# A change to a kernel

A Trainium2 kernel in raw Bass. Each change is traced through the code before it is run; then its result is given, and at the end why.

## The inputs

The reference program's inputs, by name, type and shape:

~~~text
L0_attn_x: float32 [4, 512, 256]
L0_attn_pre_norm_w: float32 [256]
L0_attn_w_a: float32 [256, 256]
L0_attn_w_i: float32 [256, 256]
L0_attn_w_v: float32 [256, 256]
L0_attn_out_proj_w: float32 [256, 256]
L0_attn_decay_bias: float32 [256]
L0_attn_ffn_norm_w: float32 [256]
L0_attn_w_gate_up: float32 [256, 2048]
L0_attn_w_down: float32 [1024, 256]
L0_ffn_w_router: float32 [256, 8]
L0_ffn_w_fc: float32 [8, 256, 256]
L0_ffn_w_proj: float32 [8, 256, 256]
~~~

## The kernel

This version passes the check below. Parts that the changes do not touch are left out, as marked.

~~~python
import concourse.bass as bass
from concourse import mybir
from contextlib import ExitStack
ALU = mybir.AluOpType
ACT = mybir.ActivationFunctionType
F32 = mybir.dt.float32
F32R = mybir.dt.float32r
F16 = mybir.dt.float16
BF16 = mybir.dt.bfloat16
I32 = mybir.dt.int32
U32 = mybir.dt.uint32
AX = mybir.AxisListType
P = 128
SCAN = 64
LN_EPS = 1e-5
RMS_EPS = 1e-6
DECAY_MIN = 1e-10
GAIN_MIN = 1e-4
LOW = -3.0e38
KB = 1024
class Chain:
    def __init__(self, eng, sem):
        self.eng, self.sem, self.n = eng, sem, 0
    def step(self, ins):
        ins.then_inc(self.sem, 1)
        self.n += 1
        self.eng.wait_ge(self.sem, self.n)
def recurrent_moe_block(nc, x, pre_norm_w, w_a, w_i, w_v, out_proj_w, decay_bias, ffn_norm_w,
                        w_gate_up, w_down, w_router, w_fc, w_proj, out):
    B, S, D = x.shape
    E = w_router.shape[1]
    FF = w_down.shape[0]
    K = D // P
    J = S // P
    T = B * J
    M = FF // P
    TOP = 2
    XG = 4
    YB = 4
    N = T * P
    ROW = D + E
    NB = (TOP * T * P - E) // P + E
# ... lines 43 to 45 left out
    xh_dram = nc.dram_tensor("xh_dram", [N + P, ROW], F32, kind="Internal").ap()
    xh_t = xh_dram[0:N, 0:D].rearrange("(b j p) d -> b p j d", p=P, j=J)
    acc_dram = [nc.dram_tensor(f"acc{u}_dram", [N + P, D], F32, kind="Internal").ap() for u in range(2)]
    acc_t = [a[0:N].rearrange("(b j p) d -> b p j d", p=P, j=J) for a in acc_dram]
    with ExitStack() as ctx:
        def sem(name):
            return ctx.enter_context(nc.semaphore(name))
        ROOM = 212000
        arena = ctx.enter_context(nc.sbuf_tensor("arena", [P, ROOM // 4], F32))
        ORIGIN = nc.sbuf_base - ROOM
        top = [0]
        def room(size):
            at = top[0]
            top[0] = (at + size + 31) // 32 * 32
            assert top[0] <= ROOM, top[0]
            return at
        SIZE = {F32: 4, F32R: 4, F16: 2, BF16: 2, I32: 4, U32: 4}
        def put(name, shape, dt=F32, at=None):
            size = SIZE[dt]
            for n in shape[1:]:
                size *= n
            at = room(size) if at is None else at
            return nc.alloc_sbuf_tensor_at(name, shape, dt, offset=ORIGIN + at)
        smalls = put("smalls", [P, 3 * K])
        PRE_W, FFN_W, BIAS = 0, K, 2 * K
        ident, ones = put("ident", [P, P]), put("ones", [P, P])
        before, ones_bf = put("before", [P, P], BF16), put("ones_bf", [P, P], BF16)
# ... lines 73 to 82 left out
        stats, mv = put("stats", [P, T, 6]), put("mv", [P, T, 2])
        tv, rn1, nb1, negm = put("tv", [P, T]), put("rn1", [P, T]), put("nb1", [P, T]), put("negm", [P, T])
# ... lines 85 to 92 left out
        def halves(name, shape, hi, lo):
            return put(name + "_hi", shape, F32R, hi), put(name + "_lo", shape, F32R, lo), put(name + "_raw", shape, F32, lo)
# ... lines 95 to 103 left out
        Waiv = halves("Waiv", [P, K, 3 * D], Waiv_at, Waiv_at + 6 * KB)
# ... lines 105 to 111 left out
        X = [put(f"X{b}", [P, J, D]) for b in range(B)]
        h2T_at = [room(8 * KB), slot_at[1]]
        hT = [(put(f"hT{c}_hi", [P, K, S], F32R, at), put(f"hT{c}_lo", [P, K, S], F32R, at + 4 * KB))
              for c, at in enumerate((Wpj_hi_at, h2T_at[0], Wpj_hi_at + 8 * KB, Wpj_hi_at))]
# ... lines 116 to 131 left out
        def small(name, shape, dt=F32):
            size = SIZE[dt]
            for n in shape[1:]:
                size *= n
            at = over[0]
            over[0] = (at + size + 31) // 32 * 32
            return put(name, shape, dt, at)
# ... lines 139 to 142 left out
        both = small("both", [P, E, T], BF16)
# ... lines 144 to 164 left out
        ps = ctx.enter_context(nc.psum_tensor("ps", [P, 8, 512], F32))
# ... lines 166 to 170 left out
        w_half, w_first_lo, neg_ready = sem("w_half"), sem("w_first_lo"), sem("neg_ready")
        w_hi, w_lo, w_minus, we_lo = (sem("w_hi"), sem("w_lo"), sem("w_minus"), sem("we_lo"))
        dve_chain, pool_chain = sem("dve_chain"), sem("pool_chain")
        var_ready, rstd_ready = sem("var_ready"), sem("rstd_ready")
        xh_ready, xh_half = [sem(f"xh_ready{b}") for b in range(B)], sem("xh_half")
        xh_stored = [sem(f"xh_stored{b}") for b in range(B)]
        xT_done, hT_hi, hT_split, wr_hi, wr_split = sem("xT_done"), sem("hT_hi"), sem("hT_split"), sem("wr_hi"), sem("wr_split")
        logit_done, logit_copied = sem("logit_done"), sem("logit_copied")
        tables_ready, q_ready = sem("tables_ready"), sem("q_ready")
        zero_row, zero_stored = sem("zero_row"), sem("zero_stored")
        x_copied = sem("x_copied")
        aiv_done, a_ready, ig_ready, iv_ready = sem("aiv_done"), sem("a_ready"), sem("ig_ready"), sem("iv_ready")
        square_ready, sqrt_ready, signal_ready, rec_ready = (sem("square_ready"), sem("sqrt_ready"),
# ... lines 184 to 202 left out
        def rows(w):
            return w.rearrange("(k p) n -> p k n", p=P)
# ... lines 205 to 213 left out
        FFN_FIRST, FFN_ALL = 6, len(pieces)
# ... lines 215 to 218 left out
        ALL = len(pieces)
        UNDER_SCAN, UNDER_ROUTING = ALL - 4, ALL - 1
        w_loaded = [sem(f"w_loaded{n}") for n in range(ALL)]
        BY_DMA = range(6, 11)
        w_whole = {n: sem(f"w_whole{n}") for n in BY_DMA}
        TX, LOGIT = 0, 7
        T1, T2, FC, PJ = 2, 3, 6, 7
        DOWN = 4
        def rec_bank(b, n):
            return 2 + (6 * b + n) % 5
        def rec_taken(b, n):
            return (a_ready, ig_ready, iv_ready)[n // 2], K * b + n % 2 + 1
        FIRST = 8
        LAST = 23
        THREE = (14, 19, 23)
        PROJECT = {11: 2, 17: 3}
        TURN = {13: 2, 20: 3}
        SLOTS, PROJECT_1, TURN_1 = 3, 4, 6
        def aside(b):
            return 6 if b == 1 else 0
        def first_block(d):
            return sum((3 if e in THREE else 2) + (e in PROJECT) + (e in TURN) for e in range(FIRST, d))
        def blocks_of(d):
            return range(first_block(d), first_block(d) + (3 if d in THREE else 2))
        def block_after(d):
            return first_block(d) + 2
        assert blocks_of(LAST)[-1] == NB - 1
        def added(i):
            return y_added[i % 2], 16 * (i // 2 + 1)
        def gu_bank(d):
            if d == 2:
                return 6
            if d < FIRST:
                return 2 * ((d + 1) % 2)
            return 0 if d <= LAST else 2 * ((d - LAST - 1) % 2)
        def gu_bank_before(d):
            for e in range(d - 1, -1, -1):
                if gu_bank(e) == gu_bank(d):
                    return e
            return None
        def half_bank(h):
            return gu_bank(B * M - 1 - h)
        def down_at(b, j):
            return (6, 0) if (b, j) == (B - 1, J - 1) else (DOWN + j // 2, j % 2)
        PRODUCTS = ((0, 0), (0, 1), (1, 0))
        block = ctx.enter_context(nc.Block())
        @block.sync
        def _(sp):
            def load_x(b):
                sp.dma_start(X[b][:, :, :], x_t[b]).then_inc(x_loaded[b], 16)
            def load_piece(n):
                sp.dma_start(pieces[n][1][2], pieces[n][0]).then_inc(w_loaded[n], 16)
# ... lines 271 to 290 left out
            sp.dma_start(xh_dram[0:N, D:ROW].rearrange("(t p) e -> p t e", p=P), w_tok[:, :, :]).then_inc(w_tok_stored, 16)
            sp.wait_ge(aiv_done, 6 * B)
            sp.wait_ge(w_whole[BY_DMA[0]], 16)
            for n in range(UNDER_SCAN, UNDER_ROUTING):
# ... lines 295 to 314 left out
        def _(pe):
            def product(dst, lhs, rhs, start, stop, group=False):
                return nc.tensor.matmul(dst, lhs, rhs, start=start, stop=stop, skip_group_check=group)
            def keep_clock(n, bank):
                for _ in range(n):
                    nc.tensor.matmul(ps[:, bank, 0:P], ones_bf[:, :], before[:, :], start=True, stop=True)
            def transpose_x(c):
                if c:
                    pe.wait_ge(xh_ready[c], 1)
                    pe.wait_ge(hT_split, K * c)
                for j in (0, 1, 3, 2) if c == 0 else range(J):
                    if (c, j) == (0, 3):
                        keep_clock(6, 7)
                    if c == 0:
                        pe.wait_ge((xh_ready[0], xh_half)[j % 2], j // 2 + 1)
                    for k in range(K):
                        last = nc.tensor.transpose(ps[:, TX + k, j * P:(j + 1) * P], X[c][:, j, k * P:(k + 1) * P],
                                                   ident[:, :])
                last.then_inc(xT_done, 1)
            def logits(c):
                pe.wait_ge(hT_split, K * (c + 1))
                if c == 0:
                    pe.wait_ge(wr_split, 1)
                for j in range(J):
                    t = J * c + j
                    for k in range(K):
                        rows_hi, rows_lo = (hT[c][h][:, k, j * P:(j + 1) * P] for h in range(2))
                        product(ps[:, LOGIT, t * 2 * E:(t + 1) * 2 * E], rows_hi,
                                Wr_two[:, k, :, :].rearrange("p h e -> p (h e)"), k == 0, False, True)
                        last = product(ps[:, LOGIT, t * 2 * E:t * 2 * E + E], rows_lo, Wr_two[:, k, 0, :],
                                       False, k == K - 1, True)
                last.then_inc(logit_done, 1)
            def aiv(b, n):
                what, r = n // 2, n % 2
                if n == 0 and b:
                    pe.wait_ge(hT_hi, K * (b + 1))
                p = 6 * b + n - 5
                if p >= 0:
                    pe.wait_ge(*rec_taken(p // 6, p % 6))
                col = what * D + r * P
                if (b, n) == (0, 0):
                    pe.wait_ge(w_hi, 1)
                    for k in range(K):
                        pe.wait_ge(hT_hi, k + 1)
                        for l in range(2):
                            if l == 1:
                                pe.wait_ge(w_first_lo, k + 1)
                            product(ps[:, rec_bank(0, 0), :], Waiv[l][:, k, 0:P], hT[0][0][:, k, :], k + l == 0, False)
                    for k in range(K):
                        pe.wait_ge(hT_split, k + 1)
                        last = product(ps[:, rec_bank(0, 0), :], Waiv[0][:, k, 0:P], hT[0][1][:, k, :], False, k == K - 1)
                for m, (l, h) in enumerate((PRODUCTS if b == 0 else ((0, 0), (1, 0), (0, 1))) if b + n else ()):
                    if b == 0 and m == 0 and r == 0:
                        pe.wait_ge(w_hi, what + 1)
                    if b == 0 and l == 1 and r == 0:
                        pe.wait_ge(w_lo, what)
                    if n == 0 and m == 2:
                        pe.wait_ge(hT_split, K * (b + 1))
                    for k in range(K):
                        last = product(ps[:, rec_bank(b, n), :], Waiv[l][:, k, col:col + P], hT[b][h][:, k, :],
                                       m + k == 0, m == 2 and k == K - 1)
                last.then_inc(aiv_done, 1)
            def output_projection(b, side):
                if side == 0:
                    pe.wait_ge(rec_ready, K * (b + 1))
                    if b == 0:
                        pe.wait_ge(wo_loaded, 16)
                        pe.wait_ge(hT_split, K * B)
                    elif b == 1:
                        pe.wait_ge(routed, 1)
                        pe.wait_ge(count_taken, 1)
                    else:
                        pe.wait_ge(*[(gu_ready, d + 1) for d in PROJECT if PROJECT[d] == b][0])
                for j in (2 * side, 2 * side + 1):
# ... lines 389 to 392 left out
            def transpose_h2(b, k):
                if k == 0:
                    pe.wait_ge(h2_ready, b + 1)
                    if b < 2:
                        pe.wait_ge(x1_done, J * (b + 1))
                    else:
                        pe.wait_ge(*[(gu_ready, d + 1) for d in TURN if TURN[d] == b][0])
                for j in range(J):
                    last = nc.tensor.transpose(ps[:, aside(b) + k, j * P:(j + 1) * P], h2[b][:, j, k * P:(k + 1) * P], ident[:, :])
                last.then_inc(h2T_done, 1)
            def count():
                pe.wait_ge(both_ready, 1)
                bothv = both[:, :, :].rearrange("p e t -> p (e t)")
                nc.tensor.matmul(ps[:, 7, 0:E * T], before[:, :], bothv, start=True, stop=True)
                nc.tensor.matmul(ps[:, 7, E * T:2 * E * T], ones_bf[:, :], bothv, start=True, stop=True).then_inc(count_done, 1)
            def slots():
                pe.wait_ge(gu_ready, 3)
                for k in range(TOP):
                    pe.wait_ge(block_ready, k + 1)
                    pe.wait_ge(lane_ready, 2 * k + 2)
                    for n in range(k * T, (k + 1) * T):
                        last = nc.tensor.matmul(ps[:, 6, 0:NB + 1], at_lane[:, n, :], id_block[:, n, :],
                                                start=n == 0, stop=n == TOP * T - 1)
                last.then_inc(slots_done, 1)
            def gate_up(d, side, part=None):
                b, m = divmod(d, M)
                if side == 0 and part in (None, 0):
# ... lines 420 to 487 left out
                    last.then_inc(down_half, 1)
            pe.wait_ge(consts_ready, 1)
            keep_clock(24, 7)
            pe.wait_ge(smalls_loaded, 48)
            nc.tensor.transpose(ps[:, 6, 0:3 * K], small_rows[:, :], ident[0:3 * K, 0:3 * K]).then_inc(smalls_turned, 1)
            keep_clock(8, 7)
            transpose_x(0)
            keep_clock(12, 7)
            aiv(0, 0)
            aiv(0, 1)
            aiv(0, 2)
            aiv(0, 3)
            logits(0)
            transpose_x(1)
            aiv(0, 4)
            aiv(0, 5)
# ... lines 504 to 544 left out
            def load_experts(i):
                n = min(XG, NB - i)
                regs = sets[i // XG % 2][:n]
                pe.reg_load(regs, expert_u[0:1, i:i + n])
                for v, reg in enumerate(regs):
                    expert[i + v] = pe.snap(reg, min_val=0, max_val=E - 1)
            def block_transpose(bank, src, done):
                for k in range(K):
                    last = nc.tensor.transpose(ps[:, bank, k * P:(k + 1) * P], src[:, k * P:(k + 1) * P], ident[:, :])
                last.then_inc(done, 1)
            def layer(bank, lhs, w, v, done):
                for n, (l, h) in enumerate(PRODUCTS):
                    for k in range(K):
                        last = product(ps[:, bank, 0:D], lhs[l][:, k, :], w[h][:, v, k, :],
                                       n + k == 0, n == 2 and k == K - 1)
                last.then_inc(done, 1)
# ... lines 561 to 646 left out
        def _(act):
            A = nc.scalar
            def gates_hi_first(k):
                if k == 0:
                    act.wait_ge(w_loaded[0], 16)
                hi, lo, raw = pieces[0][1]
                A.activation(hi[:, k, :], raw[:, k, :], ACT.Copy,
                             scale=smalls[:, PRE_W + k:PRE_W + k + 1]).then_inc(*((w_half, 1) if k == 0 else (w_hi, 1)))
            def weights_hi(n):
                if n == UNDER_SCAN:
                    act.wait_ge(aiv_done, 6 * B)
                    act.wait_ge(signal_ready, K * B)
                act.wait_ge(w_loaded[n], 16)
                hi, lo, raw = pieces[n][1]
                if n < 3:
                    for k in range(K):
                        last = A.activation(hi[:, k, :], raw[:, k, :], ACT.Copy, scale=smalls[:, PRE_W + k:PRE_W + k + 1])
                    last.then_inc(w_hi, 1)
                else:
                    A.activation(hi, raw, ACT.Copy).then_inc(w_hi, 1)
                if n in BY_DMA:
                    A.activation(lo, raw, ACT.Copy, scale=-1.0).then_inc(w_minus, 1)
            def normalise_first(h):
                act.wait_ge(rstd_ready, h + 1)
                A.activation(X[0][:, 2 * h, :], X[0][:, 2 * h, :], ACT.Identity, scale=rn1[:, 2 * h:2 * h + 1],
                             bias=nb1[:, 2 * h:2 * h + 1]).then_inc(xh_ready[0], 1)
            def normalise_x(c):
                act.wait_ge(rstd_ready, c + 2)
                for j in range(J):
                    t = J * c + j
                    last = A.activation(X[c][:, j, :], X[c][:, j, :], ACT.Identity, scale=rn1[:, t:t + 1],
                                        bias=nb1[:, t:t + 1])
                last.then_inc(xh_ready[c], 1)
            def store_xh(c):
                act.wait_ge(xh_ready[c], 1 if c else 2)
                if c == 0:
                    act.wait_ge(xh_half, 2)
                act.dma_start(xh_t[c], X[c][:, :, :]).then_inc(xh_stored[c], 16)
            def split_h(c):
                act.wait_ge(xT_done, c + 1)
                if c == 3:
                    act.wait_ge(aiv_done, 6)
                for k in range(K):
                    A.activation(hT[c][0][:, k, :], ps[:, TX + k, :], ACT.Copy).then_inc(hT_hi, 1)
            def split_router():
                act.wait_ge(router_loaded, 16)
                A.activation(Wr_two[:, :, 0, :], Wr[:, :, :], ACT.Copy).then_inc(wr_hi, 1)
            def decay(b, r):
                act.wait_ge(aiv_done, 6 * b + r + 1)
                if b == 3:
                    act.wait_ge(o_done, 2)
                A.activation(dec[b][:, r, :], ps[:, rec_bank(b, r), :], ACT.Sigmoid, bias=smalls[:, BIAS + r:BIAS + r + 1]).then_inc(a_ready, 1)
            def input_gate(b, r):
                act.wait_ge(aiv_done, 6 * b + 3 + r)
                A.activation(gi[b][:, r, :], ps[:, rec_bank(b, 2 + r), :], ACT.Sigmoid).then_inc(ig_ready, 1)
            def decay_squares(b):
                for r in range(K):
                    act.wait_ge(a_ready, K * b + r + 1)
                    if b == 1:
                        act.wait_ge(rec_ready, r + 1)
                    if b >= 2:
                        act.wait_ge(aiv_done, 6 * 3)
                    A.activation(gain[b][:, r, :], dec[b][:, r, :], ACT.Square).then_inc(square_ready, 1)
            def gains(b):
                for r in range(K):
                    act.wait_ge(square_ready, K * b + r + 1)
                    A.activation(gain[b][:, r, :], gain[b][:, r, :], ACT.Sqrt, scale=-1.0,
                                 bias=one[:, 0:1]).then_inc(sqrt_ready, 1)
            def squares(b):
                for j in range(J):
                    act.wait_ge(x1_done, J * b + j + 1)
                    last = A.activation(junk[b][:, j, :], X[b][:, j, :], ACT.Square, accum_out=ssq[:, J * b + j:J * b + j + 1])
                last.then_inc(ssq_ready, 1)
            def normalise(b, js=range(J)):
                act.wait_ge(rn2_ready, b + 1)
                for j in js:
                    last = A.activation(h2[b][:, j, :], X[b][:, j, :], ACT.Copy, scale=rn2[:, J * b + j:J * b + j + 1])
                if js[-1] == J - 1:
                    last.then_inc(h2_ready, 1)
            def split_h2(b, ks=range(K)):
                if b >= 2:
                    act.wait_ge(u_done, M * (b - 1))
                for k in ks:
                    act.wait_ge(h2T_done, K * b + k + 1)
                    A.activation(h2T[b % 2][0][:, k, :], ps[:, aside(b) + k, :], ACT.Copy,
                                 scale=smalls[:, FFN_W + k:FFN_W + k + 1]).then_inc(h2T_hi, 1)
            def probabilities():
                act.wait_ge(gap_ready, 1)
                for k, sign in enumerate((1.0, -1.0)):
                    A.activation(prob[:, k, :], gap[:, :], ACT.Sigmoid, scale=sign).then_inc(prob_ready, 1)
            def gate(d):
                act.wait_ge(g_done, d + 1)
                if d >= 2:
                    act.wait_ge(gu_split, d - 1)
                A.activation(gu[d % 2][:, :], ps[:, gu_bank(d), :], ACT.Silu).then_inc(sg_ready, 1)
            def gate_half(h):
                d = B * M - 1
                act.wait_ge(g_done, d + 1 + h)
                act.wait_ge(gu_split, d - 1)
                half = slice(h * S // 2, (h + 1) * S // 2)
                A.activation(gu[d % 2][:, half], ps[:, half_bank(h), 0:S // 2], ACT.Silu).then_inc(sg_ready, 1)
            def split_gu_half(h):
                d = B * M - 1
                act.wait_ge(gu_ready, d + 1 + h)
                act.wait_ge(down_done, d - 1)
                half = slice(h * S // 2, (h + 1) * S // 2)
                A.activation(guT[d % 2][0][:, half], gu[d % 2][:, half], ACT.Copy).then_inc(gu_hi, 1)
            def split_gu(d):
                act.wait_ge(gu_ready, d + 1)
                if d >= 2:
                    act.wait_ge(down_done, d - 1)
                A.activation(guT[d % 2][0][:, :], gu[d % 2][:, :], ACT.Copy).then_inc(gu_hi, 1)
            flat = "p k n -> p (k n)"
            def block_in(i):
                act.wait_ge(t1_done, i + 1)
                if i >= 2:
                    act.wait_ge(fc_done, i - 1)
                A.activation(xgT[i % 2][0][:, :, :].rearrange(flat), ps[:, T1, 0:D], ACT.Copy).then_inc(xg_hi, 1)
            def block_y(i):
                act.wait_ge(pj_done, i + 1)
                act.wait_ge(p_ready, i + 1)
                if i >= YB:
                    act.wait_ge(*added(i - YB))
                A.activation(yb[i % YB][:, :], ps[:, PJ, 0:D], ACT.Copy,
                             scale=p_slot[:, i % 4:i % 4 + 1]).then_inc(y_ready, 1)
            def block_middle(i):
                act.wait_ge(t2_done, i + 1)
                if i >= 2:
                    act.wait_ge(pj_done, i - 1)
                A.activation(aT[i % 2][0][:, :, :].rearrange(flat), ps[:, T2, 0:D], ACT.Copy).then_inc(a_hi, 1)
            def block_relu(i):
                act.wait_ge(fc_done, i + 1)
                if i >= 2:
                    act.wait_ge(t2_done, i - 1)
                A.activation(act_e[i % 2][:, :], ps[:, FC, 0:D], ACT.Relu).then_inc(relu_done, 1)
# ... lines 782 to 784 left out
            A.activation(sn[:, 0:1], one[:, 0:1], ACT.Sigmoid)
            act.wait_ge(smalls_turned, 1)
            A.activation(smalls[:, :], ps[:, 6, 0:3 * K], ACT.Copy).then_inc(smalls_ready, 1)
            normalise_first(0)
            act.wait_ge(smalls_ready, 1)
            gates_hi_first(0)
            normalise_first(1)
            gates_hi_first(1)
            split_h(0)
            weights_hi(1)
            weights_hi(2)
            split_router()
            decay(0, 0)
            decay(0, 1)
            normalise_x(1)
# ... lines 800 to 910 left out
        def _(dve):
            chain = Chain(dve, dve_chain)
            V = nc.vector
            def statistics(c, h=None):
                dve.wait_ge(x_loaded[c] if h is None else x_half[h], 16)
                first, end = (J * c, J * (c + 1)) if h is None else (2 * h, 2 * h + 2)
                for t in range(first, end):
                    last = V.bn_stats(stats[:, t, :], X[c][:, t % J, :])
                chain.step(last)
                for t in range(first, end):
                    last = V.bn_aggr(mv[:, t, :], stats[:, t, :])
                chain.step(last)
                V.tensor_scalar(tv[:, first:end], mv[:, first:end, 1], 1.0 + RMS_EPS,
                                LN_EPS * RMS_EPS, ALU.mult, ALU.add).then_inc(var_ready, 1)
                V.tensor_scalar(negm[:, first:end], mv[:, first:end, 0], -1.0, None, ALU.mult).then_inc(neg_ready, 1)
            def normalise_first(h):
                dve.wait_ge(rstd_ready, h + 1)
                t = 2 * h + 1
                V.tensor_scalar(X[0][:, t, :], X[0][:, t, :], mv[:, t, 0:1], rn1[:, t:t + 1],
                                ALU.subtract, ALU.mult).then_inc(xh_half, 1)
            def normalise_x(c):
                dve.wait_ge(rstd_ready, c + 2)
                for j in range(J):
                    t = J * c + j
                    last = V.tensor_scalar(X[c][:, j, :], X[c][:, j, :], mv[:, t, 0:1], rn1[:, t:t + 1],
                                           ALU.subtract, ALU.mult)
                last.then_inc(xh_ready[c], 1)
            def split_h(c):
                for k in range(K):
                    dve.wait_ge(hT_hi, K * c + k + 1)
                    V.tensor_tensor(hT[c][1][:, k, :], ps[:, TX + k, :], hT[c][0][:, k, :].bitcast(F32),
                                    ALU.subtract).then_inc(hT_split, 1)
            def split_router():
                dve.wait_ge(wr_hi, 1)
                V.tensor_tensor(Wr_two[:, :, 1, :], Wr[:, :, :], Wr_two[:, :, 0, :].bitcast(F32),
                                ALU.subtract).then_inc(wr_split, 1)
            def gated_value(b, r):
                dve.wait_ge(ig_ready, K * b + r + 1)
                dve.wait_ge(aiv_done, 6 * b + 5 + r)
                V.tensor_tensor(gi[b][:, r, :], gi[b][:, r, :], ps[:, rec_bank(b, 4 + r), :], ALU.mult).then_inc(iv_ready, 1)
            def signal(b, r):
                dve.wait_ge(sqrt_ready, K * b + r + 1)
                dve.wait_ge(iv_ready, K * b + r + 1)
                V.scalar_tensor_tensor(out=gi[b][:, r, :], in0=gain[b][:, r, :], scalar=GAIN_MIN, in1=gi[b][:, r, :],
                                       op0=ALU.max, op1=ALU.mult).then_inc(signal_ready, 1)
            def cumulate(b, r):
                dve.wait_ge(square_ready, K * b + r + 1)
                dve.wait_ge(signal_ready, K * b + r + 1)
                if b >= 2:
                    dve.wait_ge(h2T_done, K * b)
                chain.step(V.tensor_scalar(dec[b][:, r, :], dec[b][:, r, :], DECAY_MIN, None, ALU.max))
                chain.step(V.tensor_tensor_scan(cum[:, r, :], restart[:, :], dec[b][:, r, :], 0.0, ALU.max, ALU.mult))
            def recur(b, r):
                chain.step(V.scalar_tensor_tensor(out=gi[b][:, r, :], in0=cum[:, r, :], scalar=1.0, in1=gi[b][:, r, :],
                                                  op0=ALU.min, op1=ALU.mult))
                V.tensor_tensor_scan(dec[b][:, r, :], dec[b][:, r, :], gi[b][:, r, :], 0.0,
                                     ALU.mult, ALU.add).then_inc(rec_ready, 1)
            def add_residual(b, side):
                dve.wait_ge(q_ready, 1)
                dve.wait_ge(xh_stored[b], 16)
                dve.wait_ge(o_done, 2 * b + side + 1)
                for j in (2 * side, 2 * side + 1):
                    V.scalar_tensor_tensor(out=X[b][:, j, :], in0=X[b][:, j, :], scalar=q[:, J * b + j:J * b + j + 1],
                                           in1=ps[:, aside(b) + side, (j % 2) * D:(j % 2 + 1) * D],
                                           op0=ALU.mult, op1=ALU.add).then_inc(x1_done, 1)
            def split_h2(b, ks=range(K)):
                for k in ks:
                    dve.wait_ge(h2T_hi, K * b + k + 1)
                    V.scalar_tensor_tensor(out=h2T[b % 2][1][:, k, :], in0=ps[:, aside(b) + k, :], scalar=smalls[:, FFN_W + k:FFN_W + k + 1],
                                           in1=h2T[b % 2][0][:, k, :].bitcast(F32), op0=ALU.mult,
                                           op1=ALU.subtract).then_inc(h2T_split, 1)
            def take_logits():
                dve.wait_ge(logit_done, B)
                two = ps[:, LOGIT, 0:2 * T * E].rearrange("p (t h e) -> p t h e", h=2, e=E)
                chain.step(V.tensor_copy(logit[:, :, :], two[:, :, 1, :]))
                V.tensor_tensor(logit[:, :, :], logit[:, :, :], two[:, :, 0, :], ALU.add).then_inc(logit_copied, 1)
# ... lines 987 to 1008 left out
            def take_counts():
                dve.wait_ge(count_done, 1)
                flat = "p e t -> p (e t)"
                before_ps, count_ps = ps[:, 7, 0:E * T], ps[:, 7, E * T:2 * E * T]
                chain.step(V.tensor_tensor_scan(upto[:, :, :].rearrange(flat), ones[:, :], count_ps, 0.0,
                                                ALU.mult, ALU.add))
                chain.step(V.tensor_tensor(upto[:, :, :].rearrange(flat), upto[:, :, :].rearrange(flat), count_ps,
                                           ALU.subtract))
                V.tensor_tensor(slot[:, :, :].rearrange(flat), upto[:, :, :].rearrange(flat), before_ps, ALU.add)
                ins = V.tensor_reduce(cnt_e[:, :], count_ps.rearrange("p (e t) -> p e t", t=T), AX.X, ALU.add)
                ins.then_inc(count_taken, 1)
# ... lines 1020 to 1040 left out
            def blocks(k):
                tb = [P, T, NB + 1]
                mine = slice(k * T, (k + 1) * T)
                chain.step(V.tensor_tensor(at_block[:, mine, :], step16[:, None, :].to_broadcast(tb),
                                           hi_f[:, mine, None].to_broadcast(tb), ALU.is_equal))
                V.tensor_tensor(id_block[:, mine, :], at_block[:, mine, :],
                                token[:, :, None].to_broadcast(tb), ALU.mult).then_inc(block_ready, 1)
            def lanes(part):
                if part == 0:
                    dve.wait_ge(zero_stored, 48)
                n = TOP * T // 4
                mine = slice(part * n, (part + 1) * n)
                V.tensor_tensor(at_lane[:, mine, :], lane16[:, None, :].to_broadcast([P, n, P]),
                                lo_f[:, mine, None].to_broadcast([P, n, P]), ALU.is_equal).then_inc(lane_ready, 1)
            def experts():
                be = [P, NB + 1, E]
                chain.step(V.tensor_tensor(past[:, :, :], blk_end[:, None, :].to_broadcast(be),
                                           lane[:, 0:NB + 1, None].to_broadcast(be), ALU.is_le))
                chain.step(V.tensor_reduce(expert_f[:, :], past[:, :, :], AX.X, ALU.add))
                V.tensor_scalar(expert_u[:, :], expert_f[:, :], float(E - 1), None, ALU.min)
                V.tensor_scalar(one_of[:, :, 0], past[:, :, 0], -1.0, 1.0, ALU.mult, ALU.add)
                V.tensor_tensor(one_of[:, :, 1:E], past[:, :, 0:E - 1], past[:, :, 1:E],
                                ALU.subtract).then_inc(experts_ready, 1)
            def block_list():
                dve.wait_ge(slots_done, 1)
                chain.step(V.tensor_scalar(row_of[:, :], ps[:, 6, 0:NB + 1], 0.0, lane_p[:, 0:1], ALU.is_equal,
                                           ALU.mult))
                V.scalar_tensor_tensor(out=gather_u[:, :], in0=ps[:, 6, 0:NB + 1], scalar=float(N), in1=row_of[:, :],
                                       op0=ALU.add, op1=ALU.add).then_inc(routed, 1)
            def gates_lo_first(k):
                dve.wait_ge(*((w_half, 1) if k == 0 else (w_hi, 1)))
                hi, lo, raw = pieces[0][1]
                V.scalar_tensor_tensor(out=lo[:, k, :], in0=raw[:, k, :], scalar=smalls[:, PRE_W + k:PRE_W + k + 1],
                                       in1=hi[:, k, :].bitcast(F32), op0=ALU.mult, op1=ALU.subtract).then_inc(w_first_lo, 1)
            def weights_lo(n):
                dve.wait_ge(w_hi, n + 1)
                hi, lo, raw = pieces[n][1]
                V.tensor_tensor(lo, raw, hi.bitcast(F32), ALU.subtract).then_inc(we_lo, 1)
            def up(d):
                dve.wait_ge(sg_ready, d + 1)
                dve.wait_ge(u_done, d + 1)
                V.tensor_tensor(gu[d % 2][:, :], gu[d % 2][:, :], ps[:, gu_bank(d) + 1, :],
                                ALU.mult).then_inc(gu_ready, 1)
            def split_gu(d):
                dve.wait_ge(gu_hi, d + 1)
                V.tensor_tensor(guT[d % 2][1][:, :], gu[d % 2][:, :], guT[d % 2][0][:, :].bitcast(F32),
                                ALU.subtract).then_inc(gu_split, 1)
            def up_half(h):
                d = B * M - 1
                dve.wait_ge(sg_ready, d + 1 + h)
                dve.wait_ge(u_done, d + 1 + h)
                half = slice(h * S // 2, (h + 1) * S // 2)
                V.tensor_tensor(gu[d % 2][:, half], gu[d % 2][:, half], ps[:, half_bank(h) + 1, 0:S // 2],
                                ALU.mult).then_inc(gu_ready, 1)
            def split_gu_half(h):
                d = B * M - 1
                dve.wait_ge(gu_hi, d + 1 + h)
                half = slice(h * S // 2, (h + 1) * S // 2)
                V.tensor_tensor(guT[d % 2][1][:, half], gu[d % 2][:, half], guT[d % 2][0][:, half].bitcast(F32),
                                ALU.subtract).then_inc(gu_split, 1)
            def take_down(b, side):
                if side == 0:
                    dve.wait_ge(h2_ready, b + 1)
                    dve.wait_ge(down_done, M * (b + 1))
                two = X[b][:, 2 * side:2 * side + 2, :].rearrange("p j d -> p (j d)")
                last = V.tensor_tensor(two, two, ps[:, DOWN + side, :], ALU.add)
                if side == 1:
                    last.then_inc(down_added, 1)
# ... lines 1109 to 1119 left out
            def add_down(b):
                dve.wait_ge(sums_added, b + 1)
                dve.wait_ge(down_half, 1)
                two = X[b][:, 0:2, :].rearrange("p j d -> p (j d)")
                V.tensor_tensor(two, two, ps[:, DOWN, :], ALU.add).then_inc(out_ready, 1)
                for j in (2, 3):
                    dve.wait_ge(*((down_half, 2) if j == 2 else (down_done, M * (b + 1))))
                    bank, side = down_at(b, j)
                    V.tensor_tensor(X[b][:, j, :], X[b][:, j, :], ps[:, bank, side * D:(side + 1) * D],
                                    ALU.add).then_inc(out_ready, 1)
            def block_weight(i):
                dve.wait_ge(t1_done, i + 1)
                if i >= 2:
                    dve.wait_ge(p_ready, i - 1)
                if i >= 4:
                    dve.wait_ge(y_ready, i - 3)
                V.scalar_tensor_tensor(out=picks[:, i % 2, :], in0=xg[i % XG][:, D:ROW], scalar=1.0,
                                       in1=one_of[:, i, :], op0=ALU.mult, op1=ALU.mult,
                                       accum_out=p_slot[:, i % 4:i % 4 + 1]).then_inc(p_ready, 1)
            flat = "p k n -> p (k n)"
            def block_in(i):
                dve.wait_ge(xg_hi, i + 1)
                V.tensor_tensor(xgT[i % 2][1][:, :, :].rearrange(flat), ps[:, T1, 0:D],
                                xgT[i % 2][0][:, :, :].rearrange(flat).bitcast(F32), ALU.subtract).then_inc(xg_split, 1)
            def block_square(i):
                dve.wait_ge(relu_done, i + 1)
                V.tensor_tensor(act_e[i % 2][:, :], ps[:, FC, 0:D], act_e[i % 2][:, :], ALU.mult).then_inc(act_ready, 1)
            def block_middle(i):
                dve.wait_ge(a_hi, i + 1)
                V.tensor_tensor(aT[i % 2][1][:, :, :].rearrange(flat), ps[:, T2, 0:D],
                                aT[i % 2][0][:, :, :].rearrange(flat).bitcast(F32), ALU.subtract).then_inc(a_split, 1)
            statistics(0, 0)
            statistics(0, 1)
            normalise_first(0)
            normalise_first(1)
            gates_lo_first(0)
            gates_lo_first(1)
            split_h(0)
            statistics(1)
            split_router()
            statistics(2)
            statistics(3)
            normalise_x(2)
            split_h(1)
# ... lines 1164 to 1295 left out
        def _(pool):
            chain = Chain(pool, pool_chain)
            G = nc.gpsimd
# ... lines 1299 to 1314 left out
            def root_x(n, mine):
                pool.wait_ge(var_ready, n)
                chain.step(G.tensor_tensor(rn1[:, mine], tv[:, mine], minus_half[:, mine], ALU.pow))
                pool.wait_ge(neg_ready, n)
                G.tensor_tensor(nb1[:, mine], rn1[:, mine], negm[:, mine], ALU.mult).then_inc(rstd_ready, 1)
            def root_q():
                pool.wait_ge(var_ready, B + 1)
                chain.step(G.tensor_scalar(q2[:, :], mv[:, :, 1], 1.0, LN_EPS, ALU.mult, ALU.add))
                chain.step(G.tensor_tensor(qt[:, :], q2[:, :], minus_one[:, :], ALU.pow))
                chain.step(G.tensor_tensor(qt[:, :], qt[:, :], mv[:, :, 1], ALU.mult))
                chain.step(G.tensor_scalar(q2[:, :], qt[:, :], 1.0, RMS_EPS, ALU.mult, ALU.add))
                G.tensor_tensor(q[:, :], q2[:, :], half[:, :], ALU.pow).then_inc(q_ready, 1)
            def root_h2(b):
                pool.wait_ge(ssq_ready, b + 1)
                mine = slice(J * b, J * (b + 1))
                chain.step(G.tensor_scalar(sn[:, mine], ssq[:, mine], 1.0 / D, RMS_EPS, ALU.mult, ALU.add))
                G.tensor_tensor(rn2[:, mine], sn[:, mine], minus_half[:, mine], ALU.pow).then_inc(rn2_ready, 1)
            def token_weights():
                pool.wait_ge(prob_ready, TOP)
                pool.wait_ge(block_ready, 1)
                for k in range(TOP):
                    last = G.tensor_tensor(prob[:, k, :], prob[:, k, :], q2[:, :], ALU.mult)
                chain.step(last)
                te = [P, T, E]
                G.tensor_tensor(tmp[:, :, :], mask[:, 0, :, :], prob[:, 0, :, None].to_broadcast(te), ALU.mult)
                chain.step(G.tensor_tensor(lg2[:, :, :], mask[:, 1, :, :], prob[:, 1, :, None].to_broadcast(te),
                                           ALU.mult))
                G.tensor_tensor(w_tok[:, :, :], tmp[:, :, :], lg2[:, :, :], ALU.add).then_inc(w_tok_ready, 1)
            def gates_lo(n):
                pool.wait_ge(w_hi, n + 1)
                hi, lo, raw = pieces[n][1]
                chain.step(G.tensor_tensor(raw, raw, smalls[:, PRE_W:PRE_W + K, None].to_broadcast([P, K, D]), ALU.mult))
                G.tensor_tensor(lo, raw, hi.bitcast(F32), ALU.subtract).then_inc(w_lo, 1)
            def weights_whole(n):
                pool.wait_ge(w_minus, n - BY_DMA[0] + 1)
                pool.dma_start(pieces[n][1][1], pieces[n][0].bitcast(F32R), accum_op=ALU.add).then_inc(w_whole[n], 16)
            def gather(i):
                if i >= XG:
                    pool.wait_ge(t1_done, i - XG + 1)
                    pool.wait_ge(p_ready, i - XG + 1)
                pool.indirect_dma_start(out=xg[i % XG][:, :], out_offset=None, in_=xh_dram,
                                        in_offset=bass.IndirectOffsetOnAxis(ap=gather_u[:, i:i + 1], axis=0)
                                        ).then_inc(xg_loaded[i % XG], 16)
            def scatter(i):
                pool.wait_ge(y_ready, i + 1)
                if i >= 2:
                    pool.wait_ge(*added(i - 2))
                pool.indirect_dma_start(out=acc_dram[i % 2], in_=yb[i % YB][:, :], in_offset=None, compute_op=ALU.add,
                                        out_offset=bass.IndirectOffsetOnAxis(ap=gather_u[:, i:i + 1], axis=0)
                                        ).then_inc(y_added[i % 2], 16)
            def tables():
                I = dict(allow_small_or_imprecise_dtypes=True)
                G.iota(token[:, :], pattern=[[P, T]], base=-N, channel_multiplier=1, **I)
                G.iota(lane_p[:, :], pattern=[[0, 1]], base=0, channel_multiplier=1, **I)
                G.iota(rank8[:, :], pattern=[[-1, E]], base=E, channel_multiplier=0, **I)
                G.iota(step16[:, :], pattern=[[P, NB + 1]], base=0, channel_multiplier=0, **I)
                G.iota(lane16[:, :], pattern=[[1, P]], base=0, channel_multiplier=0, **I)
                G.iota(lane[:, :], pattern=[[1, P]], base=0, channel_multiplier=0, **I).then_inc(tables_ready, 1)
# ... lines 1373 to 1411 left out
_INS = ["L0_attn_x", "L0_attn_pre_norm_w", "L0_attn_w_a", "L0_attn_w_i", "L0_attn_w_v", "L0_attn_out_proj_w",
        "L0_attn_decay_bias", "L0_attn_ffn_norm_w", "L0_attn_w_gate_up", "L0_attn_w_down", "L0_ffn_w_router",
        "L0_ffn_w_fc", "L0_ffn_w_proj"]
_OUTS = [((4, 512, 256), "float32")]
def kernel(**inputs):
# ... lines 1417 to 1422 left out
    for name in _INS:
        a = _np.ascontiguousarray(inputs[name])
        arrays[f"in_{name}_dram"] = a
        args.append(nc.dram_tensor(f"in_{name}_dram", a.shape, _mybir.dt.from_np(a.dtype), kind="ExternalInput").ap())
    for i, (shape, dtype) in enumerate(_OUTS):
        dt = _mybir.dt.from_np(_np.dtype(dtype))
        args.append(nc.dram_tensor(f"out_{i}_dram", shape, dt, kind="ExternalOutput").ap())
# ... lines 1430 to 1434 left out
~~~

## The check

Each version is built for the chip and then run in the instruction-level simulator with its race detector on. The run must end, and the outputs must be finite and agree with the reference within bounds. A version can fail by a data race, a semaphore race, a deadlock, NaN or inf, wrong values, a read of memory that it has not written, or a refusal by the build. The simulator fills memory that was never written with NaN and refuses most reads of bytes that still belong to an earlier tile. The race detector takes semaphore waits and drains, with what follows from them, as order. Queue order serves between TensorE's matmuls and transposes, except in the row-tile case below; on another engine it does not order a compute instruction's write after an earlier compute instruction's read, whatever the distance. It also counts as data races, when nothing orders them, two engines on one PSUM bank and 32-partition quadrant, reads included; two matmuls from different row tiles of one tiling mode into one bank and quadrant; and two Pool instructions in which different Q7 cores both read or both write the same 16 partitions, the cores being counted from each operand's start partition. A wait on an engine's compute instruction covers its earlier compute instructions. Most reads of SBUF or PSUM bytes last written under another tensor's name are refused, padding included.

## Change 1, to the kernel above

~~~diff
--- before.py
+++ after.py
@@ -174,6 +174,7 @@
         var_ready, rstd_ready = sem("var_ready"), sem("rstd_ready")
         xh_ready, xh_half = [sem(f"xh_ready{b}") for b in range(B)], sem("xh_half")
         xh_stored = [sem(f"xh_stored{b}") for b in range(B)]
+        xT_half, hT_first_hi, hT_first_lo = sem("xT_half"), sem("hT_first_hi"), sem("hT_first_lo")
         xT_done, hT_hi, hT_split, wr_hi, wr_split = sem("xT_done"), sem("hT_hi"), sem("hT_split"), sem("wr_hi"), sem("wr_split")
         logit_done, logit_copied = sem("logit_done"), sem("logit_copied")
         tables_ready, q_ready = sem("tables_ready"), sem("q_ready")
@@ -319,21 +320,40 @@
                 for _ in range(n):
                     nc.tensor.matmul(ps[:, bank, 0:P], ones_bf[:, :], before[:, :], start=True, stop=True)
             def transpose_x(c):
-                if c:
-                    pe.wait_ge(xh_ready[c], 1)
-                    pe.wait_ge(hT_split, K * c)
-                for j in (0, 1, 3, 2) if c == 0 else range(J):
-                    if (c, j) == (0, 3):
-                        keep_clock(6, 7)
-                    if c == 0:
-                        pe.wait_ge((xh_ready[0], xh_half)[j % 2], j // 2 + 1)
+                pe.wait_ge(xh_ready[c], 1)
+                if c > 1:
+                    pe.wait_ge(hT_split, K * (c - 1))
+                for j in range(J):
                     for k in range(K):
                         last = nc.tensor.transpose(ps[:, TX + k, j * P:(j + 1) * P], X[c][:, j, k * P:(k + 1) * P],
                                                    ident[:, :])
                 last.then_inc(xT_done, 1)
+            def transpose_first(h):
+                for j in (2 * h, 2 * h + 1):
+                    pe.wait_ge(*((xh_ready[0], 1) if j == 0 else (xh_half, j)))
+                    for k in range(K):
+                        last = nc.tensor.transpose(ps[:, TX + 4 * h + k, (j % 2) * P:(j % 2 + 1) * P],
+                                                   X[0][:, j, k * P:(k + 1) * P], ident[:, :])
+                last.then_inc(xT_half, 1)
+            def first_gates(h, part):
+                cols = slice(h * S // 2, (h + 1) * S // 2)
+                if part == 0:
+                    pe.wait_ge(hT_first_hi, h + 1)
+                else:
+                    pe.wait_ge(hT_first_lo, h + 1)
+                for l in (0, 1) if part == 0 else (0,):
+                    for k in range(K):
+                        if h == 0 and part == 0:
+                            pe.wait_ge(w_first_lo if l else w_half, k + 1)
+                        for n in range(2):
+                            last = product(ps[:, rec_bank(0, n), cols], Waiv[l][:, k, n * P:(n + 1) * P],
+                                           hT[0][part][:, k, cols], h + part + l + k == 0, part == 1 and k == K - 1, True)
+                            if h == part == 1 and k == K - 1:
+                                last.then_inc(aiv_done, 1)
             def logits(c):
-                pe.wait_ge(hT_split, K * (c + 1))
-                if c == 0:
+                if c:
+                    pe.wait_ge(hT_split, K * c)
+                else:
                     pe.wait_ge(wr_split, 1)
                 for j in range(J):
                     t = J * c + j
@@ -346,30 +366,19 @@
                 last.then_inc(logit_done, 1)
             def aiv(b, n):
                 what, r = n // 2, n % 2
-                if n == 0 and b:
-                    pe.wait_ge(hT_hi, K * (b + 1))
+                if n == 0:
+                    pe.wait_ge(hT_hi, K * b)
                 p = 6 * b + n - 5
                 if p >= 0:
                     pe.wait_ge(*rec_taken(p // 6, p % 6))
                 col = what * D + r * P
-                if (b, n) == (0, 0):
-                    pe.wait_ge(w_hi, 1)
-                    for k in range(K):
-                        pe.wait_ge(hT_hi, k + 1)
-                        for l in range(2):
-                            if l == 1:
-                                pe.wait_ge(w_first_lo, k + 1)
-                            product(ps[:, rec_bank(0, 0), :], Waiv[l][:, k, 0:P], hT[0][0][:, k, :], k + l == 0, False)
-                    for k in range(K):
-                        pe.wait_ge(hT_split, k + 1)
-                        last = product(ps[:, rec_bank(0, 0), :], Waiv[0][:, k, 0:P], hT[0][1][:, k, :], False, k == K - 1)
-                for m, (l, h) in enumerate((PRODUCTS if b == 0 else ((0, 0), (1, 0), (0, 1))) if b + n else ()):
+                for m, (l, h) in enumerate(PRODUCTS if b == 0 else ((0, 0), (1, 0), (0, 1))):
                     if b == 0 and m == 0 and r == 0:
-                        pe.wait_ge(w_hi, what + 1)
+                        pe.wait_ge(w_hi, what)
                     if b == 0 and l == 1 and r == 0:
                         pe.wait_ge(w_lo, what)
                     if n == 0 and m == 2:
-                        pe.wait_ge(hT_split, K * (b + 1))
+                        pe.wait_ge(hT_split, K * b)
                     for k in range(K):
                         last = product(ps[:, rec_bank(b, n), :], Waiv[l][:, k, col:col + P], hT[b][h][:, k, :],
                                        m + k == 0, m == 2 and k == K - 1)
@@ -379,7 +388,7 @@
                     pe.wait_ge(rec_ready, K * (b + 1))
                     if b == 0:
                         pe.wait_ge(wo_loaded, 16)
-                        pe.wait_ge(hT_split, K * B)
+                        pe.wait_ge(hT_split, K * (B - 1))
                     elif b == 1:
                         pe.wait_ge(routed, 1)
                         pe.wait_ge(count_taken, 1)
@@ -491,10 +500,13 @@
             pe.wait_ge(smalls_loaded, 48)
             nc.tensor.transpose(ps[:, 6, 0:3 * K], small_rows[:, :], ident[0:3 * K, 0:3 * K]).then_inc(smalls_turned, 1)
             keep_clock(8, 7)
-            transpose_x(0)
-            keep_clock(12, 7)
-            aiv(0, 0)
-            aiv(0, 1)
+            transpose_first(0)
+            keep_clock(6, 7)
+            first_gates(0, 0)
+            transpose_first(1)
+            first_gates(0, 1)
+            first_gates(1, 0)
+            first_gates(1, 1)
             aiv(0, 2)
             aiv(0, 3)
             logits(0)
@@ -651,7 +663,7 @@
                     act.wait_ge(w_loaded[0], 16)
                 hi, lo, raw = pieces[0][1]
                 A.activation(hi[:, k, :], raw[:, k, :], ACT.Copy,
-                             scale=smalls[:, PRE_W + k:PRE_W + k + 1]).then_inc(*((w_half, 1) if k == 0 else (w_hi, 1)))
+                             scale=smalls[:, PRE_W + k:PRE_W + k + 1]).then_inc(w_half, 1)
             def weights_hi(n):
                 if n == UNDER_SCAN:
                     act.wait_ge(aiv_done, 6 * B)
@@ -670,6 +682,11 @@
                 act.wait_ge(rstd_ready, h + 1)
                 A.activation(X[0][:, 2 * h, :], X[0][:, 2 * h, :], ACT.Identity, scale=rn1[:, 2 * h:2 * h + 1],
                              bias=nb1[:, 2 * h:2 * h + 1]).then_inc(xh_ready[0], 1)
+            def split_first(h):
+                act.wait_ge(xT_half, h + 1)
+                cols = slice(h * S // 2, (h + 1) * S // 2)
+                A.activation(hT[0][0][:, :, cols], ps[:, TX + 4 * h:TX + 4 * h + 2, 0:S // 2],
+                             ACT.Copy).then_inc(hT_first_hi, 1)
             def normalise_x(c):
                 act.wait_ge(rstd_ready, c + 2)
                 for j in range(J):
@@ -678,12 +695,12 @@
                                         bias=nb1[:, t:t + 1])
                 last.then_inc(xh_ready[c], 1)
             def store_xh(c):
-                act.wait_ge(xh_ready[c], 1 if c else 2)
+                act.wait_ge(xh_ready[c], 1)
                 if c == 0:
-                    act.wait_ge(xh_half, 2)
+                    act.wait_ge(xh_half, 3)
                 act.dma_start(xh_t[c], X[c][:, :, :]).then_inc(xh_stored[c], 16)
             def split_h(c):
-                act.wait_ge(xT_done, c + 1)
+                act.wait_ge(xT_done, c)
                 if c == 3:
                     act.wait_ge(aiv_done, 6)
                 for k in range(K):
@@ -788,9 +805,9 @@
             normalise_first(0)
             act.wait_ge(smalls_ready, 1)
             gates_hi_first(0)
-            normalise_first(1)
             gates_hi_first(1)
-            split_h(0)
+            split_first(0)
+            split_first(1)
             weights_hi(1)
             weights_hi(2)
             split_router()
@@ -925,9 +942,14 @@
                 V.tensor_scalar(negm[:, first:end], mv[:, first:end, 0], -1.0, None, ALU.mult).then_inc(neg_ready, 1)
             def normalise_first(h):
                 dve.wait_ge(rstd_ready, h + 1)
-                t = 2 * h + 1
-                V.tensor_scalar(X[0][:, t, :], X[0][:, t, :], mv[:, t, 0:1], rn1[:, t:t + 1],
-                                ALU.subtract, ALU.mult).then_inc(xh_half, 1)
+                for t in (1,) if h == 0 else (2, 3):
+                    V.tensor_scalar(X[0][:, t, :], X[0][:, t, :], mv[:, t, 0:1], rn1[:, t:t + 1],
+                                    ALU.subtract, ALU.mult).then_inc(xh_half, 1)
+            def split_first(h):
+                dve.wait_ge(hT_first_hi, h + 1)
+                cols = slice(h * S // 2, (h + 1) * S // 2)
+                V.tensor_tensor(hT[0][1][:, :, cols], ps[:, TX + 4 * h:TX + 4 * h + 2, 0:S // 2],
+                                hT[0][0][:, :, cols].bitcast(F32), ALU.subtract).then_inc(hT_first_lo, 1)
             def normalise_x(c):
                 dve.wait_ge(rstd_ready, c + 2)
                 for j in range(J):
@@ -937,7 +959,7 @@
                 last.then_inc(xh_ready[c], 1)
             def split_h(c):
                 for k in range(K):
-                    dve.wait_ge(hT_hi, K * c + k + 1)
+                    dve.wait_ge(hT_hi, K * (c - 1) + k + 1)
                     V.tensor_tensor(hT[c][1][:, k, :], ps[:, TX + k, :], hT[c][0][:, k, :].bitcast(F32),
                                     ALU.subtract).then_inc(hT_split, 1)
             def split_router():
@@ -1068,12 +1090,12 @@
                 V.scalar_tensor_tensor(out=gather_u[:, :], in0=ps[:, 6, 0:NB + 1], scalar=float(N), in1=row_of[:, :],
                                        op0=ALU.add, op1=ALU.add).then_inc(routed, 1)
             def gates_lo_first(k):
-                dve.wait_ge(*((w_half, 1) if k == 0 else (w_hi, 1)))
+                dve.wait_ge(w_half, k + 1)
                 hi, lo, raw = pieces[0][1]
                 V.scalar_tensor_tensor(out=lo[:, k, :], in0=raw[:, k, :], scalar=smalls[:, PRE_W + k:PRE_W + k + 1],
                                        in1=hi[:, k, :].bitcast(F32), op0=ALU.mult, op1=ALU.subtract).then_inc(w_first_lo, 1)
             def weights_lo(n):
-                dve.wait_ge(w_hi, n + 1)
+                dve.wait_ge(w_hi, n)
                 hi, lo, raw = pieces[n][1]
                 V.tensor_tensor(lo, raw, hi.bitcast(F32), ALU.subtract).then_inc(we_lo, 1)
             def up(d):
@@ -1154,7 +1176,8 @@
             normalise_first(1)
             gates_lo_first(0)
             gates_lo_first(1)
-            split_h(0)
+            split_first(0)
+            split_first(1)
             statistics(1)
             split_router()
             statistics(2)
@@ -1341,7 +1364,7 @@
                                            ALU.mult))
                 G.tensor_tensor(w_tok[:, :, :], tmp[:, :, :], lg2[:, :, :], ALU.add).then_inc(w_tok_ready, 1)
             def gates_lo(n):
-                pool.wait_ge(w_hi, n + 1)
+                pool.wait_ge(w_hi, n)
                 hi, lo, raw = pieces[n][1]
                 chain.step(G.tensor_tensor(raw, raw, smalls[:, PRE_W:PRE_W + K, None].to_broadcast([P, K, D]), ALU.mult))
                 G.tensor_tensor(lo, raw, hi.bitcast(F32), ALU.subtract).then_inc(w_lo, 1)
~~~

### Trace

1. Hunks in order, with B=4, S=512, D=256, K=2, J=4.
- Three new semaphores: `xT_half`, `hT_first_hi`, `hT_first_lo`.
- PE `transpose_x` serves c≥1 only and waits on `hT_split` at `K * (c - 1)` for c>1. New `transpose_first(h)` writes banks 0,1 (h=0) and 4,5 (h=1), columns 0:256. New `first_gates` writes `rec_bank(0,0)`=2 and `rec_bank(0,1)`=3 in column halves. `logits` has its wait lowered by K.
- `aiv`: the (0,0) block is removed; `hT_hi`, `hT_split`, `w_hi` counts are lowered.
- `output_projection`: `hT_split` at `K * (B - 1)`.
- PE order: `transpose_first`/`first_gates` replace `transpose_x(0)`, `aiv(0,0)`, `aiv(0,1)`.
- ACT `gates_hi_first` increments `w_half` both times. New ACT `split_first`. `store_xh` and `split_h` waits change. ACT drops `normalise_first(1)` and `split_h(0)`.
- DVE `normalise_first` takes tiles 1, 2, 3. New DVE `split_first`. Waits in `split_h`, `weights_lo` and Pool `gates_lo` are lowered; `gates_lo_first` waits on `w_half` for both k.

2. Normalisation of X[0]. ACT writes j=0 (`xh_ready[0]`=1). DVE writes t=1, 2, 3 (`xh_half`=1, 2, 3). `transpose_first` waits on `(xh_half, j)` for j=1..3, matching each tile. `store_xh(0)` waits `xh_ready[0]`≥1 and `xh_half`≥3, so all four writes precede the DMA. Each semaphore has one incrementing engine.

3. Banks 0,1,4,5 on the first pass. ACT `split_first(h)` waits `xT_half`≥h+1 and reads `ps[:, 4h:4h+2, 0:256]`, all written: k picks the bank, j%2 the 128 columns. Output `hT[0][0][:, :, cols]` has shape [128,2,256], the same as the input. DVE waits `hT_first_hi`≥h+1, so its read of the same banks follows ACT's. While ACT or DVE reads banks 0,1, PE writes 7, 2, 3, 4, 5; while they read 4,5, PE writes 2,3. Can `aiv(0,2)` (bank 4) or `aiv(0,3)` (bank 5) overwrite before the reads end? `first_gates(1,1)` waits `hT_first_lo`≥2 earlier in PE's stream, which covers both engines. That wait also covers `transpose_x(1)` into banks 0,1, whose `hT_split` wait was removed, and `logits(0)` reading `hT[0][1]`.

4. Accumulation flags in `first_gates`. The start flag is `h + part + l + k == 0`: true once per bank, on the first matmul of bank 2 and of bank 3, columns 0:256. The Trainium skill, "PSUM — Partial Sum Buffer", states that a first matmul clears the written-bits over the whole bank on the quadrants written, and that a later group on disjoint columns without the flag finds its bits clear and overwrites. With 128 output partitions all four quadrants are cleared. Half 1 begins at (h=1, part=0, l=0, k=0) on columns 256:512 with bits clear, since nothing else writes banks 2,3 in between. It overwrites, then accumulates. Terms per half: hi·hi, lo·hi (part 0), hi·lo (part 1), each over k=0,1, which are the three of `PRODUCTS`. `group=True` is passed as in `logits`. Whether the simulator objects to half 0's stop before half 1 opens: the page gives the last flag no effect on the bits.

5. Operand waits in `first_gates`. For (0,0), l=0 waits `w_half`≥k+1 (ACT hi[:,k]), l=1 waits `w_first_lo`≥k+1 (DVE lo[:,k]). Columns `n * P` 0:256 lie in piece 0, width D. `aiv_done` gets 1 at n=0 and 2 at n=1 of the last k. `decay(0,0)` waits for 1 and reads bank 2 while PE finishes bank 3, a different bank. `gates_lo_first(k)` overwrites `raw[:,k]` after `w_half`≥k+1, the ACT read of that same slice.

6. Deadlock on the opening. ACT: `gates_hi_first(0,1)`, `split_first(0)` (needs `xT_half` 1: `xh_ready[0]`, `xh_half` 1, both earlier). DVE: both `normalise_first`, `gates_lo_first`, `split_first(0)` (needs `hT_first_hi` 1). PE `first_gates(0,0)` needs `w_first_lo` 2, issued before DVE blocks. `transpose_first(1)` needs `xh_half` 3. Then `xT_half` 2 releases ACT and DVE in turn. No cycle forms.

7. Counts shifted. `xT_done`, `hT_hi`, `hT_split` no longer count batch 0. `transpose_x(c)` brings `xT_done` to c, and ACT `split_h(c)` waits c. `hT_hi` reaches 2c after `split_h(c)`; DVE waits `2(c-1)+k+1`: c=1 gives 1,2; c=3 gives 5,6. `aiv(b,0)` waits `hT_hi`≥2b and `hT_split`≥2b; `logits(c)` 2c; `transpose_x(2)` 2, `transpose_x(3)` 4; `output_projection` 6, the final value. All agree. `hT[2]`, `hT[3]` aliasing rests on unchanged waits.

8. `w_hi` shift. Before, `gates_hi_first(1)` gave 1 and `weights_hi(n)` gave n+1. Now `weights_hi(n)` gives n. Printed waiters: `aiv` (`what`: 1 for n=2, 2 for n=4), `weights_lo(n)`, `gates_lo(n)`, each lowered by one. `aiv` n=0 with b=0 is no longer called, so no wait at 0 on `w_hi` arises. Whether `output_projection`, `gate_up`, `down` or the expert stages wait on `w_hi` is in lines left out; the verdict does not rest on them. A stale count there would be one too high.

9. Same-engine neighbours on ACT. `weights_hi(1)` follows `split_first(1)` and touches Waiv only. `gates_hi_first(1)` follows (0) on a different k slice. `hT[0][0]` halves are disjoint columns written once. The removed ACT `normalise_first(1)` carried `rstd_ready`≥2. Its successors on ACT: `normalise_x(1)` waits `rstd_ready`≥3 itself. Semaphore race on `rstd_ready`: Pool is the only incrementer, with one increment per wait value.

10. Same-engine neighbours on DVE. t=2 and t=3 write different slices of X[0], after `bn_stats` reads that `chain.step` covered. They read `mv[:, t, 0:1]` (chained) and `rn1` (after `rstd_ready`≥2). `split_first` reads `hT[0][0]` under its own name through `bitcast(F32)`, one PSUM input only, and writes `hT[0][1]`. Waits lost with DVE `split_h(0)`: `hT_hi` 1,2, replaced by `hT_first_hi`.

11. Later users of banks 2–5 and 7. `aiv(0,4)` goes to bank 6, `aiv(0,5)` to bank 2 after `a_ready`≥1; `aiv(1,0)` to bank 3 after `rec_taken(0,1)`, `a_ready`≥2. `keep_clock(6, 7)` writes bank 7 before `logits(0)`, in PE queue order, with no other reader then. `decay(0,1)` waits `aiv_done`≥2, reached at the last bank 3 matmul. `split_h(3)` waits `aiv_done`≥6, whose numbering is intact because `first_gates` supplies two increments. `add_residual(0)` overwrites X[0] after `o_done`, a later PE instruction than the transposes.

12. Weighing. No printed access is left unordered, the counts are consistent, and the products are complete. The riskiest new access is half 1's opening matmul without the start flag on columns 256:512 of banks 2,3, closed by the single `h + part + l + k == 0` start that cleared those banks' bits. Next is `aiv(0,2)` into bank 4, closed by `pe.wait_ge(hT_first_lo, h + 1)` at h=1. The residual risk is an unprinted `w_hi` waiter or a builder refusal. The forecast is a pass.

Verdict before the run: it passes the check (chance of passing: 77 in 100).

### Result

The version passed the check. It also gave the right result on a Trainium2 chip.

## Why change 1 passed

A near version failed with a data race:

~~~text
PsumBankConflict: PSUM bank conflict (core 0): Activation READ(ps) and the earlier PE WRITE(ps) both use PSUM bank 2, partitions 0-31, and nothing orders them: the earlier instruction is PE instruction #58 and engine Activation is only synchronized with PE instructions through #55.
Prior Instruction I-327 :  PE Matmult out=[dt.float32@ps_set+1024:[[4096, 128], [1, 256]]] in=[dt.float32r@hT0_lo_126_set+512:[[1024, 128], [1, 256]], dt.float32r@Waiv_hi_107_set+768:[[1536, 128], [1, 128]]] start_tensor_calc=False stop_tensor_calc=True tile_size=(128, 128) tile_position=(0, 0) 
[cut]
~~~

From that version to this one:

~~~diff
--- before.py
+++ after.py
@@ -333,5 +333,5 @@
                     pe.wait_ge(*((xh_ready[0], 1) if j == 0 else (xh_half, j)))
                     for k in range(K):
-                        last = nc.tensor.transpose(ps[:, TX + 2 * h + k, (j % 2) * P:(j % 2 + 1) * P],
+                        last = nc.tensor.transpose(ps[:, TX + 4 * h + k, (j % 2) * P:(j % 2 + 1) * P],
                                                    X[0][:, j, k * P:(k + 1) * P], ident[:, :])
                 last.then_inc(xT_half, 1)
@@ -686,5 +686,5 @@
                 act.wait_ge(xT_half, h + 1)
                 cols = slice(h * S // 2, (h + 1) * S // 2)
-                A.activation(hT[0][0][:, :, cols], ps[:, TX + 2 * h:TX + 2 * h + 2, 0:S // 2],
+                A.activation(hT[0][0][:, :, cols], ps[:, TX + 4 * h:TX + 4 * h + 2, 0:S // 2],
                              ACT.Copy).then_inc(hT_first_hi, 1)
             def normalise_x(c):
@@ -949,5 +949,5 @@
                 dve.wait_ge(hT_first_hi, h + 1)
                 cols = slice(h * S // 2, (h + 1) * S // 2)
-                V.tensor_tensor(hT[0][1][:, :, cols], ps[:, TX + 2 * h:TX + 2 * h + 2, 0:S // 2],
+                V.tensor_tensor(hT[0][1][:, :, cols], ps[:, TX + 4 * h:TX + 4 * h + 2, 0:S // 2],
                                 hT[0][0][:, :, cols].bitcast(F32), ALU.subtract).then_inc(hT_first_lo, 1)
             def normalise_x(c):
~~~

The tightest place is the bank choice of `transpose_first(1)`. PE issues it between `first_gates(0, 0)` and `first_gates(0, 1)`, both of which accumulate into `rec_bank(0, 0)`=2 and `rec_bank(0, 1)`=3. ACT's `split_first(1)` waits only on `xT_half`≥2, so its PSUM read runs beside `first_gates(0, 1)`, which waits only on `hT_first_lo`≥1.

`TX + 4 * h + k` puts the second half in banks 4 and 5, which PE next writes in `aiv(0, 2)` and `aiv(0, 3)`, behind `pe.wait_ge(hT_first_lo, h + 1)` at h=1.

The near version used `TX + 2 * h`, banks 2 and 3. The message names an Activation read of bank 2 against PE instruction #58, a matmul of `hT0_lo` with `Waiv_hi`, 256 columns, `stop_tensor_calc=True`: the k=1 matmul of `first_gates(0, 1)` into bank 2. ACT was synchronized only through #55, the last transpose of `transpose_first(1)`: 24 + 1 + 8 + 4 + 6 + 8 + 4 = 55 PE instructions in the printed order. That transpose brings `xT_half` to 2, so the reader is `split_first(1)`.

The rule is in the message and in the Trainium skill, "PSUM — Partial Sum Buffer": two engines must not be on one bank and quadrant at once; the chip raises an error and reads return wrong data. Those transposes also overwrite the open partial sums in columns 0:256.

The trace in hindsight. Step 3 decided it: during the reads of banks 4,5 PE writes only 2,3, and `hT_first_lo`≥2 guards the reuse of 4,5. Step 4's "nothing else writes banks 2,3" rests on the same bank choice; step 12 did not rank that choice as the main risk.

Step 9 is false in saying that `weights_hi(1)` touches Waiv only: it also reads `smalls` as its scale. That read follows `act.wait_ge(smalls_ready, 1)` and the change leaves it as it was.

Steps 7 (aliasing of `hT[2]`, `hT[3]`) and 8 (other `w_hi` waiters) rested partly on left-out lines. The pass settles those, the builder's acceptance, and half 0's stop before half 1 opens; the chip run gave the right result.

To carry over. When a change splits a transpose into halves and interleaves them with an accumulation on PE, list for each ACT or DVE read of PSUM the banks that PE writes after the instruction the reader waited on. On the same quadrants, the staging banks must differ from those of the open accumulation.
